# A hand-synchronised DLRM tower: gathered embeddings, a two-layer CIN and a three-layer MLP, pipelined over five engines with counting semaphores

A Trainium2 kernel in raw Bass, reviewed for correctness before it was run.

## The reference

~~~python
import numpy as np
import jax
import jax.numpy as jnp
def _softmax(x, axis=-1):
    return jax.nn.softmax(x, axis=axis)
def _gelu(x):
    return jax.nn.gelu(x, approximate=True)
def _silu(x):
    return jax.nn.silu(x)
def _sigmoid(x):
    return jax.nn.sigmoid(x)
def _layernorm(x, axis=-1, eps=1e-05):
    m = jnp.mean(x, axis=axis, keepdims=True)
    v = jnp.var(x, axis=axis, keepdims=True)
    return (x - m) / jnp.sqrt(v + eps)
def _scatter_add(tgt, idx, src, axis=0):
    return tgt.at[idx].add(src)
def _segment_sum(src, seg, n):
    return jax.ops.segment_sum(src, seg, n)
kernel_name = 'mk_dlrm_tower_d1_rec_r8_d1eba5'
def setup_inputs(seed: int=0):
    np.random.seed(seed)
    _w = jnp.asarray
    def _rec_inputs():
        import jax
        import jax.numpy as jnp
        _tk = jax.random.key(seed)
        dense_ctx = jax.random.normal(jax.random.fold_in(_tk, 190), (1024, 16), jnp.float32)
        ids = jnp.stack([jax.random.randint(jax.random.fold_in(_tk, 200 + f), (1024,), 0, v, jnp.int32) for f, v in enumerate([125000, 125000, 1250, 1250, 1000, 12500, 1000, 1000, 1000, 1250, 12500, 125000, 1250, 12500, 1250, 1000, 1250, 1250, 125000, 125000, 12500, 1000, 1000, 1250, 12500, 12500, 12500, 1250, 1250, 12500, 1250, 125000, 12500, 1250, 1250, 12500, 1000, 1000, 1250])], axis=1)
        tbl_0 = 0.05 * jax.random.normal(jax.random.fold_in(_tk, 500 + 0), (125000, 32), jnp.float32)
        tbl_1 = 0.05 * jax.random.normal(jax.random.fold_in(_tk, 500 + 1), (125000, 32), jnp.float32)
        tbl_2 = 0.05 * jax.random.normal(jax.random.fold_in(_tk, 500 + 2), (1250, 32), jnp.float32)
        tbl_3 = 0.05 * jax.random.normal(jax.random.fold_in(_tk, 500 + 3), (1250, 32), jnp.float32)
        tbl_4 = 0.05 * jax.random.normal(jax.random.fold_in(_tk, 500 + 4), (1000, 32), jnp.float32)
        tbl_5 = 0.05 * jax.random.normal(jax.random.fold_in(_tk, 500 + 5), (12500, 32), jnp.float32)
        tbl_6 = 0.05 * jax.random.normal(jax.random.fold_in(_tk, 500 + 6), (1000, 32), jnp.float32)
        tbl_7 = 0.05 * jax.random.normal(jax.random.fold_in(_tk, 500 + 7), (1000, 32), jnp.float32)
        tbl_8 = 0.05 * jax.random.normal(jax.random.fold_in(_tk, 500 + 8), (1000, 32), jnp.float32)
        tbl_9 = 0.05 * jax.random.normal(jax.random.fold_in(_tk, 500 + 9), (1250, 32), jnp.float32)
        tbl_10 = 0.05 * jax.random.normal(jax.random.fold_in(_tk, 500 + 10), (12500, 32), jnp.float32)
        tbl_11 = 0.05 * jax.random.normal(jax.random.fold_in(_tk, 500 + 11), (125000, 32), jnp.float32)
        tbl_12 = 0.05 * jax.random.normal(jax.random.fold_in(_tk, 500 + 12), (1250, 32), jnp.float32)
        tbl_13 = 0.05 * jax.random.normal(jax.random.fold_in(_tk, 500 + 13), (12500, 32), jnp.float32)
        tbl_14 = 0.05 * jax.random.normal(jax.random.fold_in(_tk, 500 + 14), (1250, 32), jnp.float32)
        tbl_15 = 0.05 * jax.random.normal(jax.random.fold_in(_tk, 500 + 15), (1000, 32), jnp.float32)
        tbl_16 = 0.05 * jax.random.normal(jax.random.fold_in(_tk, 500 + 16), (1250, 32), jnp.float32)
        tbl_17 = 0.05 * jax.random.normal(jax.random.fold_in(_tk, 500 + 17), (1250, 32), jnp.float32)
        tbl_18 = 0.05 * jax.random.normal(jax.random.fold_in(_tk, 500 + 18), (125000, 32), jnp.float32)
        tbl_19 = 0.05 * jax.random.normal(jax.random.fold_in(_tk, 500 + 19), (125000, 32), jnp.float32)
        tbl_20 = 0.05 * jax.random.normal(jax.random.fold_in(_tk, 500 + 20), (12500, 32), jnp.float32)
        tbl_21 = 0.05 * jax.random.normal(jax.random.fold_in(_tk, 500 + 21), (1000, 32), jnp.float32)
        tbl_22 = 0.05 * jax.random.normal(jax.random.fold_in(_tk, 500 + 22), (1000, 32), jnp.float32)
        tbl_23 = 0.05 * jax.random.normal(jax.random.fold_in(_tk, 500 + 23), (1250, 32), jnp.float32)
        tbl_24 = 0.05 * jax.random.normal(jax.random.fold_in(_tk, 500 + 24), (12500, 32), jnp.float32)
        tbl_25 = 0.05 * jax.random.normal(jax.random.fold_in(_tk, 500 + 25), (12500, 32), jnp.float32)
        tbl_26 = 0.05 * jax.random.normal(jax.random.fold_in(_tk, 500 + 26), (12500, 32), jnp.float32)
        tbl_27 = 0.05 * jax.random.normal(jax.random.fold_in(_tk, 500 + 27), (1250, 32), jnp.float32)
        tbl_28 = 0.05 * jax.random.normal(jax.random.fold_in(_tk, 500 + 28), (1250, 32), jnp.float32)
        tbl_29 = 0.05 * jax.random.normal(jax.random.fold_in(_tk, 500 + 29), (12500, 32), jnp.float32)
        tbl_30 = 0.05 * jax.random.normal(jax.random.fold_in(_tk, 500 + 30), (1250, 32), jnp.float32)
        tbl_31 = 0.05 * jax.random.normal(jax.random.fold_in(_tk, 500 + 31), (125000, 32), jnp.float32)
        tbl_32 = 0.05 * jax.random.normal(jax.random.fold_in(_tk, 500 + 32), (12500, 32), jnp.float32)
        tbl_33 = 0.05 * jax.random.normal(jax.random.fold_in(_tk, 500 + 33), (1250, 32), jnp.float32)
        tbl_34 = 0.05 * jax.random.normal(jax.random.fold_in(_tk, 500 + 34), (1250, 32), jnp.float32)
        tbl_35 = 0.05 * jax.random.normal(jax.random.fold_in(_tk, 500 + 35), (12500, 32), jnp.float32)
        tbl_36 = 0.05 * jax.random.normal(jax.random.fold_in(_tk, 500 + 36), (1000, 32), jnp.float32)
        tbl_37 = 0.05 * jax.random.normal(jax.random.fold_in(_tk, 500 + 37), (1000, 32), jnp.float32)
        tbl_38 = 0.05 * jax.random.normal(jax.random.fold_in(_tk, 500 + 38), (1250, 32), jnp.float32)
        _rk = jax.random.fold_in(_tk, 7)
        W_top1 = 0.0693375 * jax.random.normal(jax.random.fold_in(_tk, 801), (208, 512), jnp.float32)
        W_top2 = 0.0441942 * jax.random.normal(jax.random.fold_in(_tk, 802), (512, 256), jnp.float32)
        W_top3 = 0.0625 * jax.random.normal(jax.random.fold_in(_tk, 803), (256, 1), jnp.float32)
        b_top1 = jnp.zeros((512,), jnp.float32)
        b_top2 = jnp.zeros((256,), jnp.float32)
        return (dense_ctx, ids, tbl_0, tbl_1, tbl_2, tbl_3, tbl_4, tbl_5, tbl_6, tbl_7, tbl_8, tbl_9, tbl_10, tbl_11, tbl_12, tbl_13, tbl_14, tbl_15, tbl_16, tbl_17, tbl_18, tbl_19, tbl_20, tbl_21, tbl_22, tbl_23, tbl_24, tbl_25, tbl_26, tbl_27, tbl_28, tbl_29, tbl_30, tbl_31, tbl_32, tbl_33, tbl_34, tbl_35, tbl_36, tbl_37, tbl_38, W_top1, b_top1, W_top2, b_top2, W_top3)
    dense_ctx, ids, tbl_0, tbl_1, tbl_2, tbl_3, tbl_4, tbl_5, tbl_6, tbl_7, tbl_8, tbl_9, tbl_10, tbl_11, tbl_12, tbl_13, tbl_14, tbl_15, tbl_16, tbl_17, tbl_18, tbl_19, tbl_20, tbl_21, tbl_22, tbl_23, tbl_24, tbl_25, tbl_26, tbl_27, tbl_28, tbl_29, tbl_30, tbl_31, tbl_32, tbl_33, tbl_34, tbl_35, tbl_36, tbl_37, tbl_38, W_top1, b_top1, W_top2, b_top2, W_top3 = _rec_inputs()
    def _L0_rec_setup():
        import jax, jax.numpy as jnp
        import numpy as np
        LAYER_SIZES = (128, 128)
        def _cin_layer(h0, h, W):
            F0, Fi = (h0.shape[1], h.shape[1])
            K = W.shape[1]
            Wr = W.reshape(F0, Fi, K)
            return jnp.einsum('bid,bjd,ijk->bkd', h0, h, Wr)
        key = jax.random.key(seed)
        k1, k2, k3 = jax.random.split(key, 3)
        B, F0, D = (256, 39, 32)
        F1 = LAYER_SIZES[0] // 2
        x = jax.random.normal(k1, (B, F0, D), dtype=jnp.float32)
        W1 = jax.random.normal(k2, (F0 * F0, LAYER_SIZES[0]), dtype=jnp.float32) * 0.05
        W2 = jax.random.normal(k3, (F0 * F1, LAYER_SIZES[1]), dtype=jnp.float32) * 0.05
        return {'x': x, 'W1': W1, 'W2': W2}
    _L0_rec_all = _L0_rec_setup()
    _L0_rec_in = {k: v for k, v in _L0_rec_all.items() if k in ('W1', 'W2')}
    del _L0_rec_all
    return {'dense_ctx': dense_ctx, 'ids': ids, 'tbl_0': tbl_0, 'tbl_1': tbl_1, 'tbl_2': tbl_2, 'tbl_3': tbl_3, 'tbl_4': tbl_4, 'tbl_5': tbl_5, 'tbl_6': tbl_6, 'tbl_7': tbl_7, 'tbl_8': tbl_8, 'tbl_9': tbl_9, 'tbl_10': tbl_10, 'tbl_11': tbl_11, 'tbl_12': tbl_12, 'tbl_13': tbl_13, 'tbl_14': tbl_14, 'tbl_15': tbl_15, 'tbl_16': tbl_16, 'tbl_17': tbl_17, 'tbl_18': tbl_18, 'tbl_19': tbl_19, 'tbl_20': tbl_20, 'tbl_21': tbl_21, 'tbl_22': tbl_22, 'tbl_23': tbl_23, 'tbl_24': tbl_24, 'tbl_25': tbl_25, 'tbl_26': tbl_26, 'tbl_27': tbl_27, 'tbl_28': tbl_28, 'tbl_29': tbl_29, 'tbl_30': tbl_30, 'tbl_31': tbl_31, 'tbl_32': tbl_32, 'tbl_33': tbl_33, 'tbl_34': tbl_34, 'tbl_35': tbl_35, 'tbl_36': tbl_36, 'tbl_37': tbl_37, 'tbl_38': tbl_38, 'W_top1': W_top1, 'b_top1': b_top1, 'W_top2': W_top2, 'b_top2': b_top2, 'W_top3': W_top3, 'L0_rec_W1': _L0_rec_in['W1'], 'L0_rec_W2': _L0_rec_in['W2']}
def reference(dense_ctx, ids, tbl_0, tbl_1, tbl_2, tbl_3, tbl_4, tbl_5, tbl_6, tbl_7, tbl_8, tbl_9, tbl_10, tbl_11, tbl_12, tbl_13, tbl_14, tbl_15, tbl_16, tbl_17, tbl_18, tbl_19, tbl_20, tbl_21, tbl_22, tbl_23, tbl_24, tbl_25, tbl_26, tbl_27, tbl_28, tbl_29, tbl_30, tbl_31, tbl_32, tbl_33, tbl_34, tbl_35, tbl_36, tbl_37, tbl_38, W_top1, b_top1, W_top2, b_top2, W_top3, L0_rec_W1, L0_rec_W2):
    import jax
    import jax.numpy as jnp
    def _L0_rec_ref(x, W1, W2):
        import jax, jax.numpy as jnp
        import numpy as np
        LAYER_SIZES = (128, 128)
        def _cin_layer(h0, h, W):
            F0, Fi = (h0.shape[1], h.shape[1])
            K = W.shape[1]
            Wr = W.reshape(F0, Fi, K)
            return jnp.einsum('bid,bjd,ijk->bkd', h0, h, Wr)
        conv1 = _cin_layer(x, x, W1)
        half = LAYER_SIZES[0] // 2
        hidden1 = conv1[:, :half, :]
        final1 = conv1[:, half:, :]
        conv2 = _cin_layer(x, hidden1, W2)
        final = jnp.concatenate([final1, conv2], axis=1)
        return jnp.sum(final, axis=2)
    e = jnp.stack([tbl_0[ids[:, 0]], tbl_1[ids[:, 1]], tbl_2[ids[:, 2]], tbl_3[ids[:, 3]], tbl_4[ids[:, 4]], tbl_5[ids[:, 5]], tbl_6[ids[:, 6]], tbl_7[ids[:, 7]], tbl_8[ids[:, 8]], tbl_9[ids[:, 9]], tbl_10[ids[:, 10]], tbl_11[ids[:, 11]], tbl_12[ids[:, 12]], tbl_13[ids[:, 13]], tbl_14[ids[:, 14]], tbl_15[ids[:, 15]], tbl_16[ids[:, 16]], tbl_17[ids[:, 17]], tbl_18[ids[:, 18]], tbl_19[ids[:, 19]], tbl_20[ids[:, 20]], tbl_21[ids[:, 21]], tbl_22[ids[:, 22]], tbl_23[ids[:, 23]], tbl_24[ids[:, 24]], tbl_25[ids[:, 25]], tbl_26[ids[:, 26]], tbl_27[ids[:, 27]], tbl_28[ids[:, 28]], tbl_29[ids[:, 29]], tbl_30[ids[:, 30]], tbl_31[ids[:, 31]], tbl_32[ids[:, 32]], tbl_33[ids[:, 33]], tbl_34[ids[:, 34]], tbl_35[ids[:, 35]], tbl_36[ids[:, 36]], tbl_37[ids[:, 37]], tbl_38[ids[:, 38]]], axis=1)
    z = _L0_rec_ref(e, L0_rec_W1, L0_rec_W2)
    z = z.reshape(z.shape[0], -1)
    h = jnp.concatenate([z, dense_ctx], axis=1)
    h = jnp.maximum(h @ W_top1 + b_top1, 0.0)
    h = jnp.maximum(h @ W_top2 + b_top2, 0.0)
    y = h @ W_top3
    return y
_drawn_inputs = setup_inputs
def setup_inputs(seed=0):
    import zlib
    import numpy as np
    out = dict(_drawn_inputs(seed))
    spreads = {'b_top1': (0.0, 0.1), 'b_top2': (0.0, 0.1)}
    factors = {'tbl_0': 4.905,
     'tbl_1': 4.732,
     'tbl_2': 4.813,
     'tbl_3': 4.895,
     'tbl_4': 4.904,
     'tbl_5': 4.576,
     'tbl_6': 4.772,
     'tbl_7': 4.643,
     'tbl_8': 4.739,
     'tbl_9': 4.788,
     'tbl_10': 5.009,
     'tbl_11': 4.558,
     'tbl_12': 4.825,
     'tbl_13': 4.652,
     'tbl_14': 4.351,
     'tbl_15': 4.97,
     'tbl_16': 4.579,
     'tbl_17': 4.671,
     'tbl_18': 4.933,
     'tbl_19': 5.077,
     'tbl_20': 4.946,
     'tbl_21': 4.907,
     'tbl_22': 4.789,
     'tbl_23': 5.068,
     'tbl_24': 4.375,
     'tbl_25': 4.741,
     'tbl_26': 4.801,
     'tbl_27': 4.497,
     'tbl_28': 4.911,
     'tbl_29': 4.67,
     'tbl_30': 4.33,
     'tbl_31': 4.583,
     'tbl_32': 4.905,
     'tbl_33': 4.392,
     'tbl_34': 4.878,
     'tbl_35': 4.853,
     'tbl_36': 5.121,
     'tbl_37': 4.575,
     'tbl_38': 4.634,
     'L0_rec_W2': 5.796}
    for name, (base, spread) in spreads.items():
        noise = np.random.default_rng([zlib.crc32(name.encode()), seed]).standard_normal(out[name].shape)
        drawn = base * np.exp(spread * noise) if base else spread * noise
        out[name] = jnp.asarray(drawn.astype(out[name].dtype))
    for name, factor in factors.items():
        out[name] = (out[name] * factor).astype(out[name].dtype)
    return out
~~~

## The kernel

A first version; none has passed the check yet.

The kernel gathers 39 embedding rows per example, transposes them on VectorE, and splits each value into three bf16 parts. A 0/1 matmul then rebuilds rotated field stacks in full precision. Seven stack products cover every symmetric field pair, so the hidden half of the first CIN layer becomes seven accumulated matmuls. The remaining CIN outputs come from per-example Gram blocks, computed with a block-diagonal copy of x. Everything runs in 32 blocks of 8 tiles, software-pipelined through slack-primed semaphores, and the MLP runs once per 512 examples.

~~~python
def build(nc, dense_ctx, ids, tables, w1a, w1b, select, ident, w1, w2, wt1, bt1, wt2, bt2, wt3, out):
    from contextlib import ExitStack
    import concourse.bass as bass
    from concourse import mybir
    FP32 = mybir.dt.float32
    BF16 = mybir.dt.bfloat16
    I32 = mybir.dt.int32
    ALU = mybir.AluOpType
    ACT = mybir.ActivationFunctionType
    BATCH, F = ids.shape
    D = tables[0].shape[1]
    NCTX = dense_ctx.shape[1]
    K1 = w1.shape[1]
    HID = K1 // 2
    FIN1 = K1 - HID
    K2 = w2.shape[1]
    M1, M2 = wt2.shape
    ROWS = select.shape[0]
    NP = w1a.shape[1]
    P = 128
    G4 = P // D
    TB = P
    NTB = BATCH // TB
    TILES = TB // G4
    BLK = 8
    QB = TILES // BLK
    HALF = 512
    TH = HALF // P
    NH = BATCH // HALF
    TPH = NTB // NH
    ILO = (F + 1) // 2
    IHI = F - ILO
    HXW = HID + F
    GHI = HID
    FILLS = [(0, 3), (3, 6), (6, 8)]
    NF = len(FILLS)
    NZ = 2 * NP
    NG = 4
    MC1, MC2 = M1 // P, M2 // P
    NM = 2 + MC1 + MC2 + 1
    Z_FREE, MAIN_FREE, A_FREE, PG_FREE = 4, NG, 2, 2 + NF
    with ExitStack() as ctx:
        def sb(name, shape, dt=FP32):
            return ctx.enter_context(nc.sbuf_tensor(name, shape, dt))
        def pb(name):
            return ctx.enter_context(nc.psum_tensor(name, [P, 512], FP32))
        def sem(name):
            return ctx.enter_context(nc.semaphore(name))
        ids_sb = sb("ids_sb", [P, NTB, F], I32)
        idx = sb("idx", [P, F], I32)
        ident_f = sb("ident_f", [P, P])
        ident_b = sb("ident_b", [P, P], BF16)
        sel = sb("sel", [ROWS, 5 * ROWS], BF16)
        w1s = sb("w1s", [ROWS, NP, HID])
        w2f = sb("w2f", [P, ILO, K2])
        w1f = sb("w1f", [HXW, ILO, FIN1])
        wt1c = sb("wt1c", [K2, M1])
        wt1f = sb("wt1f", [FIN1 + NCTX, M1])
        wt2_sb = sb("wt2_sb", [P, MC1, M2])
        wt3_sb = sb("wt3_sb", [P, MC2])
        bt1_sb = sb("bt1_sb", [P, MC1])
        bt2_sb = sb("bt2_sb", [P, MC2])
        ctx_sb = sb("ctx_sb", [P, NTB, NCTX])
        gath = sb("gath", [P, F, D])
        xT = sb("xT", [P, F, TILES])
        resid = sb("resid", [P, BLK, F])
        parts = sb("parts", [P, 2, BLK, ROWS], BF16)
        xs = sb("xs", [ROWS, 2, 2 * HALF], BF16)
        hx = sb("hx", [P, QB, BLK, HXW])
        xblk = sb("xblk", [P, QB, BLK, G4, F])
        opA = sb("opA", [ROWS, 2, 2, 2, HALF])
        z = sb("z", [ROWS, 2 + 8, HALF])
        h_sb = sb("h_sb", [P, HALF])
        pq = sb("pq", [P, ILO, HALF])
        gq = sb("gq", [HXW, ILO, HALF])
        ctxT = sb("ctxT", [FIN1 + NCTX, BATCH])
        y_sb = sb("y_sb", [1, BATCH])
        w1a_sb = pq[0:ROWS, 8, 0:NP * HID].rearrange("p (n k) -> p n k", n=NP)
        w1b_sb = pq[0:ROWS, 9, 0:NP * HID].rearrange("p (n k) -> p n k", n=NP)
        sel_f = pq[0:ROWS, 10:12, :].rearrange("p a n -> p (a n)")[:, 0:5 * ROWS]
        r1 = pq[:, 0:MC1, :]
        r2 = pq[:, MC1:MC1 + MC2, :]
        c2_sb = pq[0:K2, MC1 + MC2, :]
        f1_sb = pq[0:FIN1 + NCTX, MC1 + MC2 + 1, :]
        bank_T = pb("bank_T")
        bank_A = [pb("bank_A0"), pb("bank_A1")]
        bank_B = [pb("bank_B0"), pb("bank_B1")]
        bank_H = pb("bank_H")
        bank_G = [pb("bank_G0"), pb("bank_G1")]
        partsT_ps = bank_T[:, :].bitcast(BF16)
        s_ids = sem("s_ids")
        s_sel = sem("s_sel")
        s_ident = sem("s_ident")
        s_w1 = sem("s_w1")
        s_ctx = sem("s_ctx")
        s_wfin = sem("s_wfin")
        s_wmlp = sem("s_wmlp")
        s_gath = sem("s_gath")
        s_out = sem("s_out")
        s_const = sem("s_const")
        s_clear = sem("s_clear")
        s_xT = sem("s_xT")
        s_resid = sem("s_resid")
        s_low = sem("s_low")
        s_z = sem("s_z")
        s_idx = sem("s_idx")
        s_issue = sem("s_issue")
        s_high = sem("s_high")
        s_mid = sem("s_mid")
        s_xcopy = sem("s_xcopy")
        s_xs = sem("s_xs")
        s_opA = sem("s_opA")
        s_h = sem("s_h")
        s_hT = sem("s_hT")
        s_pgc = sem("s_pgc")
        s_ctxT = sem("s_ctxT")
        s_fc = sem("s_fc")
        s_ctxps = sem("s_ctxps")
        s_partsT = sem("s_partsT")
        s_A = sem("s_A")
        s_B = sem("s_B")
        s_main = sem("s_main")
        s_ht = sem("s_ht")
        s_pg = sem("s_pg")
        s_fin = sem("s_fin")
        block = ctx.enter_context(nc.Block())
        @block.sync
        def _(sp):
            sp.dma_start(ids_sb[:, :, :], ids.rearrange("(t p) f -> p t f", p=P)).then_inc(s_ids, 16)
            sp.dma_start(ident_f[:, :], ident).then_inc(s_ident, 16)
            sp.dma_start(sel_f[:, :], select).then_inc(s_sel, 16)
            sp.dma_start(w1a_sb[:, :, :], w1a).then_inc(s_w1, 16)
            sp.dma_start(w1b_sb[:, :, :], w1b).then_inc(s_w1, 16)
            sp.dma_start(ctx_sb[:, :, :], dense_ctx.rearrange("(t p) c -> p t c", p=P)).then_inc(s_ctx, 16)
            w2v = w2.rearrange("(i j) m -> j i m", j=HID)
            sp.wait_ge(s_clear, 1)
            sp.dma_start(w2f[0:HID, :, :], w2v[:, 0:ILO, :]).then_inc(s_wfin, 16)
            sp.dma_start(w2f[HID:P, 0:IHI, :], w2v[:, ILO:F, :]).then_inc(s_wfin, 16)
            w1v = w1.rearrange("(c i) k -> c i k", i=F)
            sp.dma_start(w1f[0:F, :, :], w1v[:, 0:ILO, HID:K1]).then_inc(s_wfin, 16)
            sp.dma_start(w1f[GHI:HXW, 0:IHI, :], w1v[:, ILO:F, HID:K1]).then_inc(s_wfin, 16)
            sp.dma_start(wt1c[:, :], wt1[FIN1:FIN1 + K2, :]).then_inc(s_wmlp, 16)
            sp.dma_start(wt1f[0:FIN1, :], wt1[0:FIN1, :]).then_inc(s_wmlp, 16)
            sp.dma_start(wt1f[FIN1:, :], wt1[FIN1 + K2:, :]).then_inc(s_wmlp, 16)
            sp.dma_start(wt2_sb[:, :, :], wt2.rearrange("(c p) m -> p c m", p=P)).then_inc(s_wmlp, 16)
            with nc.allow_non_contiguous_dma("three small vectors"):
                sp.dma_start(wt3_sb[:, :], wt3.rearrange("(c p) o -> p (c o)", p=P)).then_inc(s_wmlp, 16)
                sp.dma_start(bt1_sb[:, :], bt1.rearrange("(c p) -> p c", p=P)).then_inc(s_wmlp, 16)
                sp.dma_start(bt2_sb[:, :], bt2.rearrange("(c p) -> p c", p=P)).then_inc(s_wmlp, 16)
            sp.wait_ge(s_fc, NM * (NH + 1))
            sp.dma_start(out.rearrange("b o -> o b"), y_sb[:, :]).then_inc(s_out, 16)
            sp.wait_ge(s_out, 16)
        @block.gpsimd
        def _(pool):
            pool.wait_ge(s_ids, 16)
            with pool.Fori(0, NTB) as t:
                with pool.If(t > 0):
                    pool.wait_ge(s_xT, t)
                nc.gpsimd.tensor_copy(idx[:, :], ids_sb[:, bass.ds(t, 1), :].rearrange("p a f -> p (a f)")).then_inc(s_idx, 1)
                pool.wait_ge(s_idx, t + 1)
                pool.sem_inc(s_issue, 1)
                for f in range(F):
                    pool.indirect_dma_start(
                        out=gath[:, f, :], out_offset=None, in_=tables[f],
                        in_offset=bass.IndirectOffsetOnAxis(ap=idx[:, f:f + 1], axis=0)).then_inc(s_gath, 16)
        def x_tiles(q):
            return xT[:, :, q * BLK:(q + 1) * BLK].rearrange("p f t -> p t f")
        def part(q, n):
            return parts[:, q % 2, :, n * F:(n + 1) * F]
        @block.vector
        def _(dve):
            dve.wait_ge(s_ident, 16)
            nc.vector.tensor_copy(ident_b[:, :], ident_f[:, :])
            dve.wait_ge(s_sel, 16)
            nc.vector.tensor_copy(sel[:, :], sel_f[:, :])
            dve.wait_ge(s_w1, 32)
            nc.vector.tensor_tensor(w1s[:, :, :], w1a_sb[:, :, :], w1b_sb[:, :, :], ALU.add).then_inc(s_const, 1)
            nc.vector.memset(xblk[:, :, :, :, :], 0.0)
            nc.vector.memset(gq[0:GHI, :, :], 0.0)
            nc.vector.memset(w1f[:, :, :], 0.0)
            nc.vector.memset(gq[GHI:HXW, IHI:ILO, :], 0.0)
            nc.vector.memset(w2f[HID:P, IHI:ILO, :], 0.0)
            nc.vector.memset(pq[HID:P, IHI:ILO, :], 0.0).then_inc(s_clear, 1)
            def transpose_tile(t):
                dve.wait_ge(s_gath, (t + 1) * (16 * F))
                nc.vector.transpose(xT[:, :, :].rearrange("p f t -> p (f t)"),
                                    gath[:, :, :].rearrange("p f d -> p (f d)")).then_inc(s_xT, 1)
            def residual(k, q):
                dve.wait_ge(s_high, k + 1)
                if not (isinstance(k, int) and k == 0):
                    dve.wait_ge(s_low, k)
                nc.vector.tensor_tensor(resid[:, :, :], x_tiles(q), part(q, 0), ALU.subtract).then_inc(s_resid, 1)
            def low_part(k, q):
                dve.wait_ge(s_mid, k + 1)
                nc.vector.tensor_tensor(part(q, 2), resid[:, :, :], part(q, 1), ALU.subtract).then_inc(s_low, 1)
            def products(k, q, group):
                a = opA[:, q % 2, :, :, :]
                dve.wait_ge(s_main, NG * k + {0: 1, 1: 4, 2: 3, 3: 6}[group])
                for h in range(2):
                    if group == 0:
                        dve.wait_ge(s_opA, 4 * k + A_FREE + 3 + h)
                        nc.vector.tensor_tensor(z[:, h, :], a[:, 0, h, :], a[:, 1, h, :], ALU.mult).then_inc(s_z, 1)
                    else:
                        v = group - 1
                        dve.wait_ge(s_B, 6 * k + 2 * v + h + 1)
                        for u in range(2):
                            nc.vector.tensor_tensor(z[:, 2 + 4 * (v % 2) + 2 * h + u, :], a[:, u, h, :],
                                                    bank_B[h][0:ROWS, :], ALU.mult).then_inc(s_z, 1)
            transpose_tile(0)
            for q in range(2):
                residual(q, q)
                low_part(q, q)
            with dve.Fori(0, NTB) as t:
                for q in range(QB):
                    k = t * QB + q
                    qn = (q + 2) % QB
                    products(k, q, 0)
                    products(k, q, 1)
                    if q < 2:
                        residual(k + 2, qn)
                    elif q == 2:
                        with dve.If(t < NTB - 1):
                            transpose_tile(t + 1)
                            residual(k + 2, qn)
                    else:
                        with dve.If(t < NTB - 1):
                            residual(k + 2, qn)
                    products(k, q, 2)
                    if q < 2:
                        low_part(k + 2, qn)
                    else:
                        with dve.If(t < NTB - 1):
                            low_part(k + 2, qn)
                    products(k, q, 3)
        @block.scalar
        def _(act):
            act.sem_inc(s_opA, A_FREE)
            act.sem_inc(s_h, 1)
            act.sem_inc(s_hT, 1)
            act.sem_inc(s_pgc, PG_FREE)
            act.sem_inc(s_fc, NM)
            def copy(dst, src):
                return nc.scalar.activation(dst, src, ACT.Copy)
            def high_part(q):
                copy(part(q, 0), x_tiles(q)).then_inc(s_high, 1)
            def mid_part(k, q):
                act.wait_ge(s_resid, k + 1)
                copy(part(q, 1), resid[:, :, :]).then_inc(s_mid, 1)
            def place_x(q):
                copy(hx[:, q, :, HID:HXW], x_tiles(q))
                for g in range(G4):
                    rows = slice(g * D, (g + 1) * D)
                    last = copy(xblk[rows, q, :, g, :], x_tiles(q)[rows])
                last.then_inc(s_xcopy, 1)
            def copy_parts(k, q):
                act.wait_ge(s_partsT, k + 1)
                copy(xs[:, q % 2, :], partsT_ps[0:ROWS, :]).then_inc(s_xs, 1)
            def copy_A(k, q):
                act.wait_ge(s_z, NZ * (k - 1) + Z_FREE)
                for u in range(2):
                    for h in range(2):
                        act.wait_ge(s_A, 4 * k + 2 * u + h + 1)
                        copy(opA[:, q % 2, u, h, :], bank_A[h][0:ROWS, :]).then_inc(s_opA, 1)
            def copy_hidden(k):
                act.wait_ge(s_main, NG * (k + 1) + MAIN_FREE)
                act.wait_ge(s_ht, k + 1)
                copy(h_sb[:, :], bank_H[:, :]).then_inc(s_h, 1)
            def copy_hiddenT(k, q):
                act.wait_ge(s_ht, k + 2)
                copy(hx[:, q, :, 0:HID].rearrange("p (g t) c -> p t g c", g=2),
                     bank_T[:, :].rearrange("p (t g c) -> p t g c", t=TH, g=2)).then_inc(s_hT, 1)
            def copy_pg(k, q, i):
                for j, (t0, t1) in enumerate(FILLS):
                    act.wait_ge(s_pg, NF * (k + 1) + j + 1)
                    src = bank_G[j % 2][:, 0:(t1 - t0) * G4 * F].rearrange("p (t g f) -> p f g t", g=G4, f=F)
                    def col(dst):
                        view = dst.rearrange("p f (i g t) -> p f i g t", i=TPH, g=G4)
                        view = view[:, :, bass.ds(i, 1), :, q * BLK + t0:q * BLK + t1]
                        return view.rearrange("p f i g t -> p f (i g) t")
                    copy(col(pq[0:HID, :, :]), src[0:HID, 0:ILO])
                    copy(col(pq[HID:P, 0:IHI, :]), src[0:HID, ILO:F])
                    copy(col(gq[0:F, :, :]), src[HID:HXW, 0:ILO])
                    copy(col(gq[GHI:HXW, 0:IHI, :]), src[HID:HXW, ILO:F]).then_inc(s_pgc, 1)
            for n in range(2):
                act.wait_ge(s_ctxps, n + 1)
                copy(ctxT[FIN1:, n * 512:(n + 1) * 512], bank_G[n][0:NCTX, :]).then_inc(s_ctxT, 1)
            act.wait_ge(s_xT, 1)
            high_part(0)
            mid_part(0, 0)
            high_part(1)
            mid_part(1, 1)
            copy_parts(0, 0)
            for u in range(2):
                for h in range(2):
                    act.wait_ge(s_A, 2 * u + h + 1)
                    copy(opA[:, 0, u, h, :], bank_A[h][0:ROWS, :]).then_inc(s_opA, 1)
            act.wait_ge(s_clear, 1)
            place_x(0)
            place_x(1)
            with act.Fori(0, NH) as hb:
                with act.Fori(0, TPH) as i:
                    t = hb * TPH + i
                    for q in range(QB):
                        k = t * QB + q
                        qp, qn, q2 = (q - 1) % QB, (q + 1) % QB, (q + 2) % QB
                        def split_ahead():
                            act.wait_ge(s_partsT, k + 1)
                            high_part(q2)
                        def before():
                            copy_hidden(k - 1)
                        def ahead_x():
                            place_x(q2)
                            mid_part(k + 2, q2)
                        if q > 0:
                            copy_hidden(k - 1)
                        else:
                            with act.If(i > 0):
                                copy_hidden(k - 1)
                        if q < 2:
                            split_ahead()
                        else:
                            with act.If(t < NTB - 1):
                                if q == 2:
                                    act.wait_ge(s_xT, t + 2)
                                split_ahead()
                        if q > 0:
                            copy_hiddenT(k - 1, qp)
                        else:
                            with act.If(i > 0):
                                copy_hiddenT(k - 1, qp)
                        if q < 2:
                            ahead_x()
                        else:
                            with act.If(t < NTB - 1):
                                ahead_x()
                        if q > 0:
                            copy_pg(k - 1, qp, i)
                        else:
                            with act.If(i > 0):
                                copy_pg(k - 1, qp, nc.s_assert_within(
                                    i - 1, 0, TPH - 1, skip_runtime_bounds_check_because="the branch is taken for i > 0"))
                        if q < QB - 1:
                            copy_parts(k + 1, qn)
                            copy_A(k + 1, qn)
                        else:
                            with act.If(t < NTB - 1):
                                copy_parts(k + 1, qn)
                                copy_A(k + 1, qn)
                last = (hb + 1) * (TPH * QB) - 1
                copy_hidden(last)
                copy_hiddenT(last, QB - 1)
                copy_pg(last, QB - 1, TPH - 1)
                done = hb * NM
                def fin(n):
                    act.wait_ge(s_fin, done + n + 1)
                    return bank_G[n % 2]
                copy(c2_sb[:, :], fin(0)[0:K2, :]).then_inc(s_fc, 1)
                act.wait_ge(s_ctxT, 2)
                copy(f1_sb[FIN1:, :], ctxT[FIN1:, bass.ds(hb * HALF, HALF)])
                b1 = fin(1)
                copy(f1_sb[0:FIN1, 0:HALF // 2], b1[0:FIN1, 0:HALF // 2])
                copy(f1_sb[0:FIN1, HALF // 2:HALF], b1[64:64 + FIN1, 0:HALF // 2]).then_inc(s_fc, 1)
                act.wait_ge(s_wmlp, 16 * 7)
                for c in range(MC1):
                    nc.scalar.activation(r1[:, c, :], fin(2 + c)[:, :], ACT.Relu, bias=bt1_sb[:, c:c + 1]).then_inc(s_fc, 1)
                for c in range(MC2):
                    nc.scalar.activation(r2[:, c, :], fin(2 + MC1 + c)[:, :], ACT.Relu, bias=bt2_sb[:, c:c + 1]).then_inc(s_fc, 1)
                copy(y_sb[:, bass.ds(hb * HALF, HALF)], fin(NM - 1)[0:1, :]).then_inc(s_fc, 1)
        @block.tensor
        def _(pe):
            pe.sem_inc(s_main, MAIN_FREE)
            pe.sem_inc(s_ht, 1)
            pe.sem_inc(s_pg, NF)
            pe.sem_inc(s_z, Z_FREE)
            def matmul(dst, lhsT, rhs, first=True, last=True):
                return nc.tensor.matmul(dst, lhsT, rhs, start=first, stop=last)
            def transpose_parts(k, q):
                pe.wait_ge(s_low, k + 1)
                pe.wait_ge(s_hT, k)
                for t in range(BLK):
                    last = nc.tensor.transpose(partsT_ps[0:ROWS, t * P:(t + 1) * P], parts[:, q % 2, t, :], ident_b[:, :])
                last.then_inc(s_partsT, 1)
            def operand(n, q, h, bank, signal):
                matmul(bank[h][0:ROWS, :], sel[:, n * ROWS:(n + 1) * ROWS],
                       xs[:, q % 2, h * HALF:(h + 1) * HALF]).then_inc(signal, 1)
            def operand_A(k, q, u):
                if u == 0:
                    pe.wait_ge(s_xs, k + 1)
                for h in range(2):
                    pe.wait_ge(s_opA, 4 * k + 2 * u + h + 1)
                    operand(u, q, h, bank_A, s_A)
            def operand_B(k, q, v, h):
                pe.wait_ge(s_z, NZ * k + Z_FREE + (-2 + 2 * h if v == 0 else 4 * v + 2 * h))
                operand(2 + v, q, h, bank_B, s_B)
            def main(k, group):
                if group == 0:
                    pe.wait_ge(s_h, k + 1)
                pe.wait_ge(s_z, NZ * k + Z_FREE + 2 + 4 * group)
                room = 2 + 4 * ((group - 1) % 2)
                slots = [(0, 0, 1)] if group == 0 else [(2 * group - 1 + u, room + u, room + 2 + u) for u in range(2)]
                for prod, *zs in slots:
                    for h in range(2):
                        last = matmul(bank_H[64 * h:64 * h + HID, :], w1s[:, prod, :], z[:, zs[h], :],
                                      first=prod == 0, last=prod == NP - 1)
                last.then_inc(s_main, 1)
            def transpose_hidden(k):
                pe.wait_ge(s_h, k + 2)
                with_t = k + 1
                pe.wait_ge(s_xs, with_t + 1)
                for t in range(TH):
                    last = nc.tensor.transpose(bank_T[:, t * P:(t + 1) * P], h_sb[:, t * P:(t + 1) * P], ident_f[:, :])
                last.then_inc(s_ht, 1)
            def fill_pg(k, q, j):
                if j == 0:
                    pe.wait_ge(s_hT, k + 2)
                    pe.wait_ge(s_xcopy, k + 1)
                pe.wait_ge(s_pgc, NF * k + j - 1 + PG_FREE)
                for n, t in enumerate(range(*FILLS[j])):
                    last = matmul(bank_G[j % 2][0:HXW, n * G4 * F:(n + 1) * G4 * F], hx[:, q, t, :],
                                  xblk[:, q, t, :, :].rearrange("p g f -> p (g f)"))
                last.then_inc(s_pg, 1)
            pe.wait_ge(s_ident, 16)
            pe.wait_ge(s_ctx, 16)
            for n in range(2):
                for t in range(NTB // 2):
                    last = nc.tensor.transpose(bank_G[n][0:NCTX, t * P:(t + 1) * P], ctx_sb[:, n * NTB // 2 + t, :], ident_f[:, :])
                last.then_inc(s_ctxps, 1)
            pe.wait_ge(s_const, 1)
            pe.wait_ge(s_ctxT, 2)
            pe.wait_ge(s_low, 1)
            for t in range(BLK):
                last = nc.tensor.transpose(partsT_ps[0:ROWS, t * P:(t + 1) * P], parts[:, 0, t, :], ident_b[:, :])
            last.then_inc(s_partsT, 1)
            operand_A(0, 0, 0)
            operand_A(0, 0, 1)
            with pe.Fori(0, NH) as hb:
                with pe.Fori(0, TPH) as i:
                    t = hb * TPH + i
                    for q in range(QB):
                        k = t * QB + q
                        qp, qn = (q - 1) % QB, (q + 1) % QB
                        def earlier(step, arg=None):
                            def run():
                                if arg is None:
                                    transpose_hidden(k - 1)
                                else:
                                    fill_pg(k - 1, qp, arg)
                            if q > 0:
                                run()
                            else:
                                with pe.If(i > 0):
                                    run()
                        operand_B(k, q, 0, 0)
                        operand_B(k, q, 0, 1)
                        earlier("hidden")
                        main(k, 0)
                        operand_B(k, q, 1, 0)
                        earlier("fill", 0)
                        operand_B(k, q, 1, 1)
                        main(k, 1)
                        operand_B(k, q, 2, 0)
                        earlier("fill", 1)
                        operand_B(k, q, 2, 1)
                        if q < QB - 1:
                            transpose_parts(k + 1, qn)
                        else:
                            with pe.If(t < NTB - 1):
                                transpose_parts(k + 1, qn)
                        main(k, 2)
                        earlier("fill", 2)
                        if q < QB - 1:
                            operand_A(k + 1, qn, 0)
                            operand_A(k + 1, qn, 1)
                        else:
                            with pe.If(t < NTB - 1):
                                operand_A(k + 1, qn, 0)
                                operand_A(k + 1, qn, 1)
                        main(k, 3)
                last_k = (hb + 1) * (TPH * QB) - 1
                pe.wait_ge(s_h, last_k + 2)
                with pe.If(hb < NH - 1):
                    pe.wait_ge(s_xs, last_k + 2)
                for t in range(TH):
                    last = nc.tensor.transpose(bank_T[:, t * P:(t + 1) * P], h_sb[:, t * P:(t + 1) * P], ident_f[:, :])
                last.then_inc(s_ht, 1)
                for j in range(NF):
                    fill_pg(last_k, QB - 1, j)
                done = hb * NM
                pe.wait_ge(s_wfin, 16 * 4)
                pe.wait_ge(s_wmlp, 16 * 7)
                pe.wait_ge(s_pgc, NF * (last_k + 1) + PG_FREE)
                for f in range(ILO):
                    last = matmul(bank_G[0][:, :], w2f[:, f, :], pq[:, f, :], f == 0, f == ILO - 1)
                last.then_inc(s_fin, 1)
                for f in range(ILO):
                    for h in range(2):
                        last = matmul(bank_G[1][64 * h:64 * h + FIN1, 0:HALF // 2], w1f[:, f, :],
                                      gq[:, f, h * HALF // 2:(h + 1) * HALF // 2], f == 0, f == ILO - 1)
                last.then_inc(s_fin, 1)
                for c in range(MC1):
                    pe.wait_ge(s_fc, done + NM + max(2, 2 + c - 1))
                    cols = slice(c * P, (c + 1) * P)
                    matmul(bank_G[c % 2][:, :], wt1c[:, cols], c2_sb[:, :], True, False)
                    matmul(bank_G[c % 2][:, :], wt1f[:, cols], f1_sb[:, :], False, True).then_inc(s_fin, 1)
                for c in range(MC2):
                    pe.wait_ge(s_fc, done + NM + 2 + MC1)
                    for kc in range(MC1):
                        last = matmul(bank_G[c % 2][:, :], wt2_sb[:, kc, c * P:(c + 1) * P], r1[:, kc, :], kc == 0, kc == MC1 - 1)
                    last.then_inc(s_fin, 1)
                pe.wait_ge(s_fc, done + NM + NM - 1)
                for kc in range(MC2):
                    last = matmul(bank_G[0][0:1, :], wt3_sb[:, kc:kc + 1], r2[:, kc, :], kc == 0, kc == MC2 - 1)
                last.then_inc(s_fin, 1)
                pe.wait_ge(s_fc, done + NM + NM)
ROTATIONS = [(0, 0, 0), (19, 9, 29), (17, 0, 21), (4, 14, 28), (7, 3, 16)]
PRODUCTS = [(0, 1), (0, 2), (1, 2), (0, 3), (1, 3), (0, 4), (1, 4)]
def pair_rows(fields):
    seen, direct, swapped = set(), [], []
    for a, b in PRODUCTS:
        for ra, rb in zip(ROTATIONS[a], ROTATIONS[b]):
            distance = min((ra - rb) % fields, (rb - ra) % fields)
            new = distance not in seen
            seen.add(distance)
            for i in range(fields):
                p, q = (i + ra) % fields, (i + rb) % fields
                direct.append(p * fields + q if new else -1)
                swapped.append(q * fields + p if new and distance else -1)
    assert len(seen) == fields // 2 + 1
    return direct, swapped
def kernel(**inputs):
    import numpy as np
    import concourse.bacc as bacc
    from concourse import mybir
    from concourse.bass_utils import run_bass_kernel_spmd
    batch, fields = inputs["ids"].shape
    hidden = inputs["L0_rec_W1"].shape[1] // 2
    rows = 3 * fields
    w1 = np.asarray(inputs["L0_rec_W1"])
    padded = np.concatenate([w1[:, :hidden], np.zeros((1, hidden), w1.dtype)])
    w1a, w1b = (np.ascontiguousarray(padded[np.array(r)].reshape(len(PRODUCTS), rows, hidden).transpose(1, 0, 2))
                for r in pair_rows(fields))
    select = np.zeros((3, fields, 5, 3, fields), np.float32)
    for n, rots in enumerate(ROTATIONS):
        for r, off in enumerate(rots):
            for i in range(fields):
                select[:, (i + off) % fields, n, r, i] = 1.0
    arrays = {"dense_ctx": inputs["dense_ctx"], "ids": inputs["ids"]}
    arrays.update({f"tbl_{f}": inputs[f"tbl_{f}"] for f in range(fields)})
    arrays.update({"w1a": w1a, "w1b": w1b, "select": select.reshape(rows, 5 * rows), "ident": np.eye(128, dtype=np.float32),
                   "w1": w1, "w2": inputs["L0_rec_W2"], "wt1": inputs["W_top1"], "bt1": inputs["b_top1"],
                   "wt2": inputs["W_top2"], "bt2": inputs["b_top2"], "wt3": inputs["W_top3"]})
    nc = bacc.Bacc("TRN2", target_bir_lowering=False, num_devices=1)
    feeds, aps = {}, {}
    for name, a in arrays.items():
        a = np.ascontiguousarray(a)
        feeds[f"in_{name}"] = a
        aps[name] = nc.dram_tensor(f"in_{name}", a.shape, mybir.dt.from_np(a.dtype), kind="ExternalInput").ap()
    out = nc.dram_tensor("out_y", (batch, 1), mybir.dt.float32, kind="ExternalOutput").ap()
    build(nc, aps["dense_ctx"], aps["ids"], [aps[f"tbl_{f}"] for f in range(fields)], aps["w1a"], aps["w1b"],
          aps["select"], aps["ident"], aps["w1"], aps["w2"], aps["wt1"], aps["bt1"], aps["wt2"], aps["bt2"], aps["wt3"], out)
    result = run_bass_kernel_spmd(nc, [feeds], core_ids=[0])
    return result.results[0]["out_y"]
~~~

## The check

The check is the build for the chip, then a run in the instruction-level simulator with its race detector on. The run must end, and the outputs must be finite and agree with the reference within bounds. The ways it can end:

A. it passes
B. a data race: two accesses to the same memory (SBUF, PSUM or DRAM) that nothing orders, a PSUM bank conflict among them
C. a semaphore race: a wait that different increments can meet, or an increment or clear that is not ordered with a wait and can change what the wait sees
D. deadlock or hang: instructions wait on each other for ever, whether the build finds the cycle, the simulator stops, or the run times out
E. NaN or inf turns up in an output or on the way
F. wrong values: finite, but they differ from the reference by more than the check allows
G. a read of memory that was never written or still holds another tile's data, or an access out of bounds
H. the build refuses the kernel: no space, an operand or instruction that the hardware rules do not allow, or a check of the builder such as low-precision accumulation
I. the chip stops the program with an error

## The review, before the run

**Sizes.** SBUF comes to about 210.5 kB per partition. The Trainium skill's SBUF page leaves roughly 208 KiB (212,992 bytes), so it fits with about 2.4 kB spare. PSUM uses exactly eight one-bank tensors.

**s_z (14 per block, primed 4).**
- `main` waits for `NZ * k + Z_FREE + 2 + 4 * group`, the running product count.
- `operand_B` for v=0 waits for 14k+2 or 14k+4, the end of the last `bank_B[h]` reads of block k-1. Later v wait for 14k+4+4v+2h, which is exact.
- PE primes this semaphore and DVE counts on it. DVE's first increment follows `s_opA`, hence `s_A`, hence PE after its priming, so the increments are ordered.

**s_main (primed 4).** The thresholds `{0: 1, 1: 4, 2: 3, 3: 6}` equal the last reader of each z slot: main(k-1,0), main(k-1,3), main(k-1,2) and main(k,1).

**bank_A and opA.** `4 * k + 2 * u + h + 1` with 2 primed means copy n-2 is done, the previous user of that bank. `copy_A` waits for all products of k-2, matching `q % 2`.

**bank_T (shared).**
- `transpose_hidden(k-1)` waits for `s_xs` ≥ k+1, so partsT(k) has been copied out.
- `transpose_parts(k+1)` waits for `s_hT` ≥ k+1, so hiddenT(k-1) has been copied out.
- At the half boundary `pe.wait_ge(s_xs, last_k + 2)` covers partsT(16).

**bank_G, the place of least trust.** The fills use banks 0, 1, 0. The wait `NF * k + j - 1 + PG_FREE` for j=0 is 3k+4, while releasing bank 0 from fill (k-1,2) needs 3k+5. Alone it is one short. However, j=0 also waits for `s_hT` ≥ k+2. ACT issues `copy_hiddenT(k)` after all of `copy_pg(k-1)`, so the read is finished. For j=1, 3k+5 exceeds the needed 3k+4. For j=2, 3k+6 is exact. After an MLP phase, `pe.wait_ge(s_fc, done + NM + NM)` covers the bank.

**xT reuse.** `transpose_tile(t+1)` runs at q=2 after group 0 of that block, which needs `copy_A(4t+2)`. ACT issues that after `place_x(3)`, `high_part` and the `mid_part` that waits for `residual` of tile t, so all readers are done. The gather of t+1 waits for `s_xT`, which also protects `gath` and `idx`.

**Same-engine dependencies.** `resid` goes through `s_mid`, xT to `residual` through `s_high`, `idx` through `s_idx`, and ctxT through `s_ctxT`.

**pq overlays.** Staging rows 8–11 are consumed before `s_clear`. `c2_sb`, `f1_sb`, `r1` and `r2` (rows 0–7) are written after fin(0), when PE has read pq. The next half writes pq after the y copy. Zero row 19 on partitions 64–127 is never overwritten.

**MLP counts.** There are nine `s_fin` and nine `s_fc` increments per half. SP waits for 27 = 9 + 18. `s_wmlp` has seven DMAs and `s_wfin` four, both waited in full.

**Deadlock.** In steady state each wait leads to earlier work. At q=2 ACT waits for `s_xT`. DVE reaches that transpose after products 0 and 1, whose operands PE issued before needing ACT's hiddenT. The `i > 0` and `t < NTB - 1` branches agree across engines.

**Mathematics.** The rotations give distances 0 to 19, each new once; the duplicate 9 is zeroed. W2 and W1 layouts, the half-column order and the z/ctx concatenation match the reference. Three bf16 parts keep about 24 bits.

**PSUM accumulation.** Interleaved h groups use partitions 0–63 and 64–127. The skill's PSUM page makes the start flag act per quadrant, so neither clears the other.

**Uninitialised reads.** gq rows 39–63, the unused half of row 19 and the off-diagonal xblk are all zeroed before use.

**Residual doubts.** These are builder acceptance of `"(c p) o -> p (c o)"` with a size-one axis, the many register-valued waits, and the thin SBUF margin.

Chances: A 0.69, B 0.07, C 0.04, D 0.03, E 0.01, F 0.04, G 0.02, H 0.09, I 0.01.

Forecast: A

## The result

The version passed the check.

## Why

No earlier version and no run with a part removed is shown. The pass shows that this version is sound under the simulator and its race detector. The reasons below come from the code and its counts, and every slip named is not run.

**bank_G.** The fills of a block use banks 0, 1, 0. `pe.wait_ge(s_pgc, NF * k + j - 1 + PG_FREE)` gives 3k+4, 3k+5 and 3k+6.
- Freeing bank 0 from the last fill of block k-1 needs 3k+5, so the first wait is one short by itself.
- `pe.wait_ge(s_hT, k + 2)` closes it. That value comes from `copy_hiddenT(k)`, which ACT issues after every copy of `copy_pg(k-1)`. The `s_h` ≥ k+2 wait that PE passes before the hidden transposes of block k covers it too, because `copy_hidden(k)` also follows `copy_pg(k-1)`.
- If ACT issued the hidden transpose copy before the previous block's `copy_pg`, `s_hT` ≥ k+2 would no longer cover ACT's read of bank 0.

**bank_B.** Each block adds 14 to `s_z`, on top of 4. For v=0, `operand_B` waits for 14k+2 and 14k+4. These are the counts after the last two products of block k-1 that read each bank. Later waits, 14k+4+4v+2h, land on the count after that bank's previous reads. Two less in any of these later waits would let PE write under a VectorE read. The v=0 waits have a second cover for k > 0: `main(k-1, 3)`, earlier on PE, already waits for 14k+4.

**bank_T.** It holds the split parts and the hidden block in turn.
- `transpose_hidden(k-1)` waits for `s_xs` ≥ k+1, so parts k have been copied out.
- `transpose_parts(k+1)` waits for `s_hT` ≥ k+1, so hidden k-1 has been copied out.
- Between the halves, `pe.wait_ge(s_xs, last_k + 2)` keeps the same rule, because the parts of the next half's first block are already in the bank.

**xs, hx and xblk.**
- `copy_parts(k)` reuses the buffer of k-2. Its `s_partsT` wait is met by transposes that PE issues after all operands of block k-1.
- `place_x(q2)` in block k reuses the slot of block k-2. ACT has already run `copy_pg(k-2)`, which waits for every fill that read the slot.

**z and opA.** The `s_main` thresholds 4k+1, 4k+4, 4k+3 and 4k+6 are the last readers of each z slot. `copy_A` waits for all products of block k-2, the last user of its half of `opA`.

**Gathers.** All 39 gathers of a tile share `s_gath`. The next tile's gathers start only after `pool.wait_ge(s_xT, t)`. A full count of (t+1)·624 therefore cannot be made up from a later tile. Without that wait, early completions could fill the count and `gath` could be overwritten while in use.

**Progress.** At q=2 ACT waits for the next tile's transpose. On DVE that transpose stands after groups 0 and 1 of the same block. PE issues the operands for those before anything that needs ACT's later steps, so this wait closes no cycle.

**Values.** The 21 stack pairs give distances 0 to 19, with 9 twice, and the second 9 takes the zero row. `assert len(seen) == fields // 2 + 1` guards the coverage of the twenty distances. The unused row 19 and the gaps in `gq`, `w1f`, `w2f` and `xblk` are cleared before use.

**Space.** The tensors add up to 210,478 bytes per partition.

**Not settled.** The pass does not show which waits are redundant or how close the output is to the bound.

## On a chip

No chip run is shown. Several places, bank_G's first fill among them, rely on one increment covering ACT's earlier instructions. The Trainium skill's PSUM page calls that engine's queue strict FIFO, which supports the step, but real timing and fp32 matmul error on a chip remain open.

## The review in hindsight

The forecast was right. The deciding step was in the bank_G paragraph: the review computed that the `s_pgc` wait "Alone it is one short", then did not stop there. It found the second wait in the same function, `s_hT` ≥ k+2, and placed `copy_hiddenT(k)` after `copy_pg(k-1)` in ACT's order. Stopping at the first number would have led to a forecast of B.

One gap is real. The review never wrote out the reuse of `xs`, `parts`, `hx` and `xblk`, although each is overwritten while other engines run. They are safe: `s_partsT` covers `xs` and `parts`, and the `s_pg` waits inside `copy_pg` cover `hx` and `xblk`. A reader has to derive that. The gathers' shared semaphore was also covered only in passing.

The 0.09 on a build refusal was a fair doubt that reading alone could not close, and the build accepted the kernel.

## What to carry to other kernels

In a kernel synchronised by hand with primed counters, write each wait as a number. Compare it with the exact count after the last access to the buffer being reused. When a wait comes out short, look for a second wait in the same step or earlier on the waiting engine, and trace which instructions are complete on the signalling engine when its increment fires before calling it a race. Issue order alone does not show completion for DMAs, for an increment on a sequencer instruction, or between the cores of GpSimd. Do the same at the edges of outer loops, where guarded steps are skipped and the buffer's last user changes.
